# A change to a kernel

A Trainium2 kernel in raw Bass. Each change is traced through the code before it is run; then its result is given, and at the end why.

## The inputs

The reference program's inputs, by name, type and shape:

~~~text
x: float32 [4, 512, 128]
ctx_1024: float32 [4, 32, 128]
mask_SxS2_bk0: bool [512, 32]
g_xattn: float32 [2]
g_ffn: float32 [2]
L0_xattn_Wq: float32 [128, 128]
L0_xattn_Wkv: float32 [128, 256]
L0_ffn_Wr: float32 [8, 128]
L0_ffn_Wqkv: float32 [8, 128, 384]
L0_ffn_Wo: float32 [8, 128, 128]
L1_xattn_Wq: float32 [128, 128]
L1_xattn_Wk: float32 [128, 128]
L1_xattn_Wv: float32 [128, 128]
L1_xattn_Wo: float32 [128, 128]
L1_ffn_ln_gamma: float32 [128]
L1_ffn_ln_beta: float32 [128]
L1_ffn_router_w: float32 [8, 128]
L1_ffn_gate_up_w: float32 [8, 768, 128]
L1_ffn_down_w: float32 [8, 128, 384]
L1_ffn_shared_gate_up_w: float32 [256, 128]
L1_ffn_shared_down_w: float32 [128, 128]
~~~

## The kernel

This version passes the check below. Parts that the changes do not touch are left out, as marked.

~~~python
from contextlib import ExitStack
import numpy as np
import concourse.bass as bass
from concourse import mybir
F32 = mybir.dt.float32
F16 = mybir.dt.float16
BF16 = mybir.dt.bfloat16
I32 = mybir.dt.int32
U32 = mybir.dt.uint32
ALU = mybir.AluOpType
ACT = mybir.ActivationFunctionType
AX = mybir.AxisListType
ds = bass.ds
P = 128
B, S, D = 4, 512, 128
T = S // P
NT = B * T
KC = 32
E = 8
J = S // E
H = 16
HD = D // H
HC = P // KC
NC = H // HC
NROT = 64
FF = 384
FC = FF // P
NF = 2 * FC
WS = 256.0
TP = 2 * P
REG = B * S + TP
TILES = (2 * B * S + E * (TP - 1)) // TP
ROUNDS = -(-TILES // 4)
TTAB = 4 * ROUNDS + 8
PAY_W = D + 3
LN_EPS = 1e-5
TOPV = -3.0e38
NQ = 2 * D + D + 1
W_QK = 0
W_GU = W_QK + E * 2 * D
W_DN = W_GU + E * 2 * FF
W_SG = W_DN + E * FC * D
W_SD = W_SG + 2 * D
W_END = W_SD + D
CH = 512
CHUNKS = -(-W_END // CH)
SH = 2
EARLY = 12
AT_ONCE = 3
WLOAD = 4
WRING = 3 * WLOAD
NX = E * B // 2
TAB_BANK = (2, 6, 5, 7)
A_EVERY = 3
A_PE = {"xt": 6, "scores": 8, "et": 10, "mix": 12, "xt2": 21, "logits": 22}
A_ACT = {"norm": 2, "xt_out": 3, "exp": 6, "et_out": 7, "norm2": 15, "xt2_out": 18, "high": 61}
A_DVE = {"stats": -23, "shift": 13, "sum": 13, "add": 18, "logits_out": 41}
A_POOL = {"rstd": -44, "rstd2": 11, "low": 28}
X_EVERY = 3
X_PE = {"project": 0, "turn": 6, "scores": 6.5, "et": 11, "mix": 14}
X_ACT = {"rows": 2, "turn_out": 4.5, "exp": 6, "et_out": 10.5, "high": 15}
X_DVE = {"rotate": 0, "max": 6, "scale": 7, "low": 16}
C_EVERY = 1
C_PE = {"first_key": -5.25, "scatter": -5.2, "keys": -5.1, "xt": 0.5, "scores": 1.6, "et": 3, "pv": 4, "ot": 5.5, "w": 6, "turn": 9.1,
        "logits": 10.5, "rank": 11.4}
C_ACT = {"early_chunk": -4.9, "keys_out": -4.8, "last_key_out": -1.95, "first_norm": -1.9, "chunk": -1.15, "norm": 1.1, "xt_out": 1.8, "exp": 3.2, "e1t": 4.5, "ont": 6.5, "norm2": 8,
         "high": 8.6, "turn_out": 10.8, "exp_logits": 11.4}
C_DVE = {"residual": -4.8, "shift": 1.9, "over_sum": 4.4, "add": 6.3, "affine": 7.6, "low": 8.9,
         "shift_logits": 10.4, "route": 10.9, "slots": 12}
C_POOL = {"rstd": -4.6, "early_low": -5.3, "low": -0.9, "rstd2": 6.5, "send": 12.5, "send2": 16.1}
C_FIRST = 3
C_ID, C_HM, C_HR, C_S, C_STP, C_EREG, C_I8, C_P8, C_2T = 0, 128, 144, 160, 208, 256, 264, 272, 280
C_END = C_2T + NT
G_ID, G_IOTA, G_TRIG, G_COMB, G_TRI, G_ONE = 0, 128, 192, 704, 832, 960
G_END = 1088
def skewed(n, every, at):
    return [(stage, i) for _, i, stage in sorted((every * i + slot, i, stage) for stage, slot in at.items() for i in range(n))]
def build(nc, x_in, ctx_in, mask_in, gx_in, gf_in, wq0_in, wkv0_in, wr0_in, wv0_in, wo0_in, wk1_in,
          wq1_in, wv1_in, wo1_in, gamma_in, beta_in, router_in, wbig_in, c32_in, c16_in, cbf_in,
          pad_in, out):
    disp = nc.dram_tensor("dispatched_rows", ((E + 1) * REG, PAY_W), F32).ap()
    ytok = nc.dram_tensor("expert_rows", (2 * B * S, D), F32).ap()
# ... lines 83 to 85 left out
    with ExitStack() as ctx:
        def sb(name, shape, dt=F32):
            return ctx.enter_context(nc.sbuf_tensor(name, shape, dt))
        def sem(name):
            return ctx.enter_context(nc.semaphore(name))
        psum = ctx.enter_context(nc.psum_tensor("bank", [P, 8 * 512], F32))
        bank = [psum[:, i * 512:(i + 1) * 512] for i in range(8)]
        x = sb("x", [P, NT, D])
        c32 = sb("c32", [P, C_END])
        c16 = sb("c16", [P, G_END], F16)
        cbf = sb("cbf", [P, 2 * P], BF16)
        ident = c32[:, C_ID:C_ID + P]
        ident16 = c16[:, G_ID:G_ID + P]
        identbf = cbf[:, 0:P]
        causal = cbf[:, P:2 * P]
        tg = sb("tanh_gates", [P, 4])
        graw = sb("graw", [P, 4])
        st = sb("bn_raw", [P, NT, 6])
        mv = sb("mean_var", [P, NT, 2])
        ve = sb("var_eps", [P, NT])
        rstd = sb("rstd", [P, NT])
        nmr = sb("minus_mean_rstd", [P, NT])
        mhalf = sb("minus_half", [P, NT])
        ctxr = sb("ctx_t", [P, B, HC, KC])
        wq0 = sb("wq0", [P, D])
        wkv0 = sb("wkv0", [P, 2 * D])
        wr0 = sb("wr0", [P, E])
        region_w = sb("region_w", [P, 2 * E * D])
        wv0 = region_w[:, 0:E * D].rearrange("p (e d) -> p e d", d=D)
        wo0 = region_w[:, E * D:2 * E * D].rearrange("p (e d) -> p e d", d=D)
        qk = region_w[:, 0:8 * D].rearrange("p (q h d) -> p q h d", q=4, h=2)
        qkt = region_w[:, E * D:E * D + 8 * P].rearrange("p (q n) -> p q n", q=4)
        wk1 = sb("wk1", [P, D])
        wq1 = sb("wq1", [P, D])
        wv1 = sb("wv1", [P, D])
# ... lines 121 to 123 left out
        router = sb("router", [P, E])
        router16 = sb("router16", [P, 2, E], F16)
        mask8 = sb("mask8", [P, T, KC], mybir.dt.uint8)
        maskf = sb("maskf", [P, T, KC])
        maskbf = sb("mask_bias", [P, T, KC], BF16)
        anyk = sb("any_key", [P, T])
        k0t = sb("k0t", [P, B * KC])
        k1t = sb("k1t", [P, B, KC])
        wk0 = sb("wq_k0", [P, B, KC])
        v0 = sb("v0", [KC, B, D])
        vblk = sb("v_blocks", [P, B, H, HD + 1])
        wf = sb("w_scaled", [P, WRING * CH])
        wh = sb("w_high", [P, CHUNKS * CH], F16)
        wl = sb("w_low", [P, CHUNKS * CH], F16)
        vwh = sb("vwo_high", [P, E, D + 1], F16)
        vwl = sb("vwo_low", [P, E, D + 1], F16)
        xh = sb("x_hat", [P, NT, D])
        region_t = sb("region_t", [P, NT * PAY_W])
        xt = region_t[:, 0:B * S].rearrange("p (b s) -> p b s", b=B)
        tab = region_t[:, 0:E * 2 * D].rearrange("p (e h d) -> p e h d", e=E, h=2)
        pay = region_t[:, :].rearrange("p (n w) -> p n w", w=PAY_W)
        es = sb("cross_sub", [P, B, T, KC])
        nm = sb("neg_max", [P, B, T])
        zs = sb("z_sum", [P, B, T])
        rz = sb("r_z", [P, B, T])
        et0 = sb("cross_e_t", [KC, B, S])
        region_s = sb("region_s", [P, 2 * NT * D], F16)
        xs = region_s[:, :].rearrange("p (h n d) -> p h n d", h=2, n=NT)
        yh = region_s[:, 0:E // 2 * B * D].rearrange("p (g b d) -> p g b d", g=E // 2, b=B)
        yl = region_s[:, E // 2 * B * D:E * B * D].rearrange("p (g b d) -> p g b d", g=E // 2, b=B)
        lg = sb("logits0", [P, T, B, E])
        region_k = sb("region_k", [P, 4, S])
        work, sel = (region_k[0:B * E, i, :] for i in range(2))
        selt = sb("chosen_t", [P, P], F16)
        esl, etl = (region_k[:, i, :].rearrange("p (q n) -> p q n", q=4) for i in (1, 2))
        vv = xh
        rpa = region_k[:, 0, 0:4 * D].rearrange("p (q h d) -> p q h d", q=4, h=2)
        top8 = sb("top8", [B * E, 8])
        pos = sb("slot_of_token", [P, T, B, E])
        region_p = sb("region_p", [P, NT * E * J // 2])
        pick = region_p[:, :].bitcast(F16).rearrange("p (n c) -> p n c", n=NT)
        a1 = region_p[:, 0:B * H * KC].rearrange("p (b c) -> p b c", b=B)
        ntt = region_p[:, B * H * KC:2 * B * H * KC].bitcast(F16).rearrange("p (h n) -> p h n", h=2)
        region_q = sb("region_q", [P, NT * E * J // 2])
        pickt = region_q[:, :].bitcast(F16).rearrange("p (n g c) -> p n g c", n=NT, g=E // 2)
        vwf = region_q[:, 0:E * (D + 1)].rearrange("p (e d) -> p e d", e=E)
        yk = region_q[:, :].rearrange("p (n w) -> p n w", n=NT)
        region_x = sb("region_x", [P, 2 * E * B * J], F16)
        xg = region_x[:, :].rearrange("p (h e b j) -> p h e b j", h=2, e=E, b=B)
        trg = sb("trig_gathered", [P, E, B, J], F16)
        rpb = sb("rope_b", [P, 4, 2, NROT])
        lsl = sb("exp_neg_logit", [P, 4])
# ... lines 176 to 179 left out
        kbl = region_p[:, B * H * KC:2 * B * H * KC].rearrange("p (b c) -> p b c", b=B)
        vrep = es[:, :, :, :].rearrange("p b t k -> p b (t k)")
        e1 = region_k[:, 0:2, :]
        e1t = region_k[:, 2:4, :]
        xf = region_x[:, :].bitcast(F32)
        xtc = xf[:, 0:2 * P].rearrange("p (r n) -> p r n", r=2)
# ... lines 186 to 225 left out
        HB = 2 * FF
# ... lines 227 to 238 left out
        gates_loaded = sem("gates_loaded")
        c16_loaded = sem("c16_loaded")
        vo0_loaded = sem("vo0_loaded")
        layer1_loaded = sem("layer1_loaded")
        w_loaded = [sem(f"w_loaded{i}") for i in range(-(-CHUNKS // WLOAD))]
        stored = sem("stored")
        v_link = sem("v_link")
# ... lines 246 to 248 left out
        k0_out = sem("k0_out")
        v0_out = sem("v0_out")
        wqk0_made = sem("wqk0_made")
        wqk0_out = sem("wqk0_out")
        tanh_done = sem("tanh_done")
        pre0_stats = sem("pre0_stats")
        pre0_rstd = sem("pre0_rstd")
# ... lines 256 to 258 left out
        cross0_scores = sem("cross0_scores")
        cross0_shifted = sem("cross0_shifted")
        cross0_exp = sem("cross0_exp")
        cross0_exp_turned = sem("cross0_exp_turned")
        cross0_exp_out = sem("cross0_exp_out")
        cross0_mixed = sem("cross0_mixed")
        sel_stats = sem("sel_stats")
        sel_rstd = sem("sel_rstd")
        sel_normed = sem("sel_normed")
        sel_turned = sem("sel_turned")
        sel_turned_out = sem("sel_turned_out")
        sel_high = sem("sel_high")
        sel_low = sem("sel_low")
        sel_logits = sem("sel_logits")
        sel_logits_out = sem("sel_logits_out")
        w_high_done = sem("w_high_done")
        w_low_done = sem("w_low_done")
        vwo_made = sem("vwo_made")
        vwo_scaled = sem("vwo_scaled")
        vwo_split = sem("vwo_split")
        logit_rows = sem("logit_rows")
        slot_rows_made = sem("slot_rows_made")
        slot_rows_turned = sem("slot_rows_turned")
        chosen_out = sem("chosen_out")
        slots_counted = sem("slots_counted")
        one_hot_made = sem("one_hot_made")
        gathered = sem("gathered")
# ... lines 286 to 308 left out
        k1_out = sem("k1_out")
# ... lines 310 to 377 left out
        def wait(eng, s, v):
            if not isinstance(v, int) or v > 0:
                eng.wait_ge(s, v)
        block = ctx.enter_context(nc.Block())
        @block.sync
        def _(eng):
            eng.dma_start(x[:, 0:T, :], x_v[:, 0:T, :]).then_inc(x_loaded[0], 16)
            eng.dma_start(ctxr[:, :, :, :], ctx_in).then_inc(ctx_loaded, 16)
            eng.dma_start(wkv0[:, :], wkv0_in).then_inc(ctx_loaded, 16)
            eng.dma_start(wq0[:, :], wq0_in).then_inc(ctx_loaded, 16)
            for b in range(1, B):
                eng.dma_start(x[:, b * T:(b + 1) * T, :], x_v[:, b * T:(b + 1) * T, :]).then_inc(x_loaded[b], 16)
            eng.dma_start(graw[:, 0:2], gx_in.rearrange("(a n) -> a n", a=1).partition_broadcast(P)).then_inc(gates_loaded, 16)
            eng.dma_start(graw[:, 2:4], gf_in.rearrange("(a n) -> a n", a=1).partition_broadcast(P)).then_inc(gates_loaded, 16)
            eng.dma_start(wr0[:, :], wr0_in).then_inc(gates_loaded, 16)
            eng.dma_start(wv0, wv0_in).then_inc(vo0_loaded, 16)
            eng.dma_start(wo0, wo0_in).then_inc(vo0_loaded, 16)
            eng.dma_start(c16[:, :], c16_in).then_inc(c16_loaded, 16)
            eng.dma_start(cbf[:, :], cbf_in).then_inc(c16_loaded, 16)
            eng.dma_start(wk1[:, :], wk1_in).then_inc(layer1_loaded, 16)
            eng.dma_start(wq1[:, :], wq1_in).then_inc(layer1_loaded, 16)
            eng.dma_start(wv1[:, :], wv1_in).then_inc(layer1_loaded, 16)
# ... lines 400 to 432 left out
            for b in range(B):
                if b < B - 1:
                    eng.wait_ge(sum_done, b + 1)
                else:
                    eng.wait_ge(last_added, 2)
                eng.dma_start(out_v[:, b * T:(b + 1) * T, :], x[:, b * T:(b + 1) * T, :]).then_inc(stored, 16)
            eng.wait_ge(stored, 16 * B)
        @block.scalar
        def _(act):
            act.dma_start(c32[:, :], c32_in).then_inc(c32_loaded, 16)
            nc.scalar.preload_act_table(ACT.Exp)
            act.wait_ge(k0_made, 1)
            act.activation(k0t[:, :], bank[7][:, 0:B * KC], ACT.Copy).then_inc(k0_out, 1)
            act.wait_ge(wqk0_made, 1)
            act.activation(wk0[:, :, :].rearrange("p b k -> p (b k)"), bank[7][:, P:P + B * KC], ACT.Copy).then_inc(wqk0_out, 1)
            act.activation(v0[:, :, :].rearrange("p b k -> p (b k)"), bank[6][0:KC, :], ACT.Copy).then_inc(v0_out, 1)
            act.wait_ge(gates_loaded, 48)
            act.activation(tg[:, :], graw[:, :], ACT.Tanh).then_inc(tanh_done, 1)
            def normalise(b, ready, done):
                act.wait_ge(ready, b + 1)
                for t in range(b * T, (b + 1) * T):
                    last = act.activation(xh[:, t, :], x[:, t, :], ACT.Identity, bias=nmr[:, t:t + 1],
                                          scale=rstd[:, t:t + 1])
                last.then_inc(done, 1)
            def split_high(i):
                if i % WLOAD == 0:
                    act.wait_ge(w_loaded[i // WLOAD], 16)
                n = min(CH, W_END - i * CH)
                r = slice(i % WRING * CH, i % WRING * CH + n)
                act.activation(wf[:, r], wf[:, r], ACT.Copy, scale=WS).then_inc(a_link, 1)
                act.wait_ge(a_link, i + 1)
                act.activation(wh[:, i * CH:i * CH + n], wf[:, r], ACT.Copy).then_inc(w_high_done, 1)
            for stage, b in skewed(B, A_EVERY, A_ACT):
                if stage == "norm":
                    act.wait_ge(x_loaded[b], 16)
                    normalise(b, pre0_rstd, pre0_normed)
                elif stage == "norm2":
                    act.wait_ge(pre0_turned, b + 1)
                    normalise(b, sel_rstd, sel_normed)
                elif stage == "xt_out":
                    act.wait_ge(pre0_turned, b + 1)
                    act.activation(xt[:, b, :], bank[b % 2][:, :], ACT.Copy).then_inc(pre0_turned_out, 1)
                elif stage == "exp":
                    act.wait_ge(cross0_shifted, b + 1)
                    act.activation(es[:, b, :, :], es[:, b, :, :], ACT.Exp, scale=D ** -0.5).then_inc(cross0_exp, 1)
                elif stage == "et_out":
                    act.wait_ge(cross0_exp_turned, b + 1)
                    act.activation(et0[:, b, :], bank[3][0:KC, :], ACT.Copy).then_inc(cross0_exp_out, 1)
                elif stage == "high":
                    act.wait_ge(sel_normed, b + 1)
                    act.activation(xs[:, 0, b * T:(b + 1) * T, :], xh[:, b * T:(b + 1) * T, :], ACT.Copy).then_inc(sel_high, 1)
                elif stage == "xt2_out":
                    act.wait_ge(sel_turned, b + 1)
                    act.activation(xt[:, b, :], bank[b % 2][:, :], ACT.Copy).then_inc(sel_turned_out, 1)
            for i in range(AT_ONCE):
                split_high(i)
            for h in range(2):
                act.wait_ge(vwo_made, h + 1)
                act.activation(vwf[:, 4 * h:4 * h + 4, 0:D], bank[4 + h][:, :].rearrange("p (e d) -> p e d", d=D),
                               ACT.Copy, scale=WS).then_inc(vwo_scaled, 1)
            act.activation(vwf[:, :, D], wr0[:, :], ACT.Copy, scale=WS).then_inc(vwo_scaled, 1)
            act.wait_ge(vwo_scaled, 3)
            act.activation(vwh[:, :, :], vwf[:, :, :], ACT.Copy).then_inc(vwo_scaled, 1)
            act.wait_ge(kv1_made, 1)
            act.activation(k1t[:, :, :].rearrange("p b k -> p (b k)"), bank[2][:, 0:B * KC], ACT.Copy).then_inc(k1_out, 1)
            act.activation(vrep[:, :, :].rearrange("p b k -> p (b k)"), bank[3][:, :], ACT.Copy).then_inc(v1_out, 1)
            for i in range(AT_ONCE, EARLY):
                split_high(i)
            act.wait_ge(vwo_split, 1)
            for b in range(B):
                for t in range(T):
# ... lines 504 to 511 left out
            for q in range(2, 4):
                act.wait_ge(tables_made, q + 1)
                act.activation(tab[:, 2 * q:2 * q + 2, :, :].rearrange("p e h d -> p (e h d)"), bank[TAB_BANK[q]][:, :],
                               ACT.Copy, scale=1.0 / WS).then_inc(tables_out_late, 1)
            for stage, n in skewed(NX, X_EVERY, X_ACT):
                q = n % 4
                if stage == "rows":
# ... lines 519 to 523 left out
                    act.activation(vv[:, q, :], bank[n % 2][:, 2 * D:3 * D], ACT.Copy, scale=1.0 / WS)
                    act.activation(lsl[:, q:q + 1], bank[n % 2][:, 3 * D:3 * D + 1], ACT.Exp, scale=-1.0 / WS).then_inc(rows_out, 1)
                elif stage == "turn_out":
                    act.wait_ge(qk_turned, n + 1)
                    wait(act, slot_scores, n - 3)
                    act.activation(qkt[:, q, :], bank[2 + n % 2][:, 0:2 * P], ACT.Copy, scale=D ** -0.25).then_inc(qk_turned_out, 1)
                elif stage == "exp":
                    act.wait_ge(slot_max, n + 1)
# ... lines 532 to 542 left out
            for stage, t in skewed(NT, C_EVERY, C_ACT):
# ... lines 544 to 550 left out
                elif stage == "first_norm" and t == 0 or stage == "norm" and t % T == 0 and t > 0:
                    act.wait_ge(pre1_rstd, b + 1)
                    for u in range(t, t + T):
                        act.activation(xh[:, u, :], x[:, u, :], ACT.Identity, bias=nmr[:, u:u + 1],
                                       scale=rstd[:, u:u + 1]).then_inc(pre1_normed, 1)
                elif stage == "norm2" and t % T == T - 1:
                    normalise(b, ffn_rstd, ffn_normed)
# ... lines 558 to 565 left out
                elif stage == "exp":
                    act.wait_ge(cross1_shifted, t + 1)
                    act.activation(e1[:, t % 2, :], e1[:, t % 2, :], ACT.Exp, scale=HD ** -0.5).then_inc(cross1_exp, 1)
                elif stage == "xt_out":
                    act.wait_ge(pre1_turned, t + 1)
# ... lines 571 to 580 left out
                elif stage == "exp_logits" and t % T == T - 1:
                    act.wait_ge(route_shifted, b + 1)
                    act.activation(prob[:, b * T:(b + 1) * T, :], prob[:, b * T:(b + 1) * T, :], ACT.Exp,
                                   scale=1.0 / WS).then_inc(route_exp, 1)
            act.wait_ge(top2_difference, 1)
            act.activation(gexp[:, :], gexp[:, :], ACT.Exp).then_inc(top2_exp, 1)
            nc.scalar.preload_act_table(ACT.Silu)
            def shared_act(b0, b1):
                for b in range(b0, b1 + 1):
                    if b > b0:
                        act.wait_ge(sh_hidden, b)
                        act.activation(hsp[:, (b - 1) % 2, 0:S], hs[:, 2 + (b - 1) % 2, :], ACT.Copy).then_inc(sh_high, 1)
                    if b < b1:
                        act.wait_ge(sh_gate_up, 2 * b + 1)
                        wait(act, sh_hidden, b - 1)
                        act.activation(hs[:, b % 2, :], bank[2 * (b % 2)][:, :], ACT.Silu, scale=1.0 / WS).then_inc(sh_silu, 1)
            shared_act(0, SH)
            for s in range(-2, TILES):
# ... lines 599 to 607 left out
                if 0 <= s + 1 < TILES:
                    act.wait_ge(gate_made, s + 2)
                    wait(act, hidden_done, s)
                    act.activation(sil[:, 1 - v, :], gu_ps[1 - v][:, 0:HB], ACT.Silu, scale=1.0 / WS).then_inc(silu_done, 1)
            act.wait_ge(hidden_low, TILES)
            act.wait_ge(down_made, TILES)
# ... lines 614 to 616 left out
            for c in range(2):
                for t in range((B - 1) * T, NT):
                    last = act.activation(yk[:, t, c * D:(c + 1) * D], yk[:, t, c * D:(c + 1) * D], ACT.Copy,
                                          scale=gate[:, t, c:c + 1])
                last.then_inc(last_gated, 1)
        @block.gpsimd
        def _(pool):
            links = [0]
            def link(ins):
                links[0] += 1
                ins.then_inc(g_link, 1)
                pool.wait_ge(g_link, links[0])
            def bcp(ap, n):
                p, a = ap.shape
                return ap.rearrange("p (a o) -> p a o", o=1).to_broadcast((p, a, n))
            link(pool.memset(mhalf[:, :], -0.5))
            def rstd_of(b, ready, done):
                n = slice(b * T, (b + 1) * T)
                pool.wait_ge(ready, b + 1)
                pool.tensor_scalar(nmr[:, n], mv[:, n, 0], -1.0, 0.0, ALU.mult, ALU.add)
                link(pool.tensor_scalar(ve[:, n], mv[:, n, 1], LN_EPS, 1.0, ALU.add, ALU.mult))
                link(pool.tensor_tensor(rstd[:, n], ve[:, n], mhalf[:, n], ALU.pow))
                pool.tensor_tensor(nmr[:, n], nmr[:, n], rstd[:, n], ALU.mult).then_inc(done, 1)
            def split_low(i):
                pool.wait_ge(w_high_done, i + 1)
                n = min(CH, W_END - i * CH)
                r = slice(i % WRING * CH, i % WRING * CH + n)
                c = slice(i * CH, i * CH + n)
                pool.tensor_tensor(wl[:, c], wf[:, r], wh[:, c], ALU.subtract).then_inc(w_low_done, 1)
            for stage, b in skewed(B, A_EVERY, A_POOL):
                n = slice(b * T, (b + 1) * T)
                if stage == "rstd":
                    rstd_of(b, pre0_stats, pre0_rstd)
                elif stage == "rstd2":
                    rstd_of(b, sel_stats, sel_rstd)
                elif stage == "low":
                    pool.wait_ge(sel_high, b + 1)
# ... lines 654 to 657 left out
            for i in range(AT_ONCE):
                split_low(i)
            pool.wait_ge(vwo_scaled, 4)
            pool.tensor_tensor(vwl[:, :, :], vwf[:, :, :], vwh[:, :, :], ALU.subtract).then_inc(vwo_split, 1)
            for i in range(AT_ONCE, EARLY):
                split_low(i)
# ... lines 664 to 674 left out
            pool.wait_ge(one_hot_turned, NT)
            pool.wait_ge(k1_out, 1)
            for b in range(B):
                pool.tensor_tensor(kbl[:, b, :].rearrange("p (h k) -> p h k", k=KC),
                                   k1t[:, b, :].rearrange("p (a k) -> p a k", a=1).to_broadcast((P, H, KC)),
                                   bcp(c32[:, C_HM:C_HM + H], KC), ALU.mult).then_inc(k_blocks_done, 1)
            def send_rows(b, tiles_of_b):
                for t in tiles_of_b:
                    for c in range(2):
                        pool.indirect_dma_start(disp, bass.IndirectOffsetOnAxis(slot[:, b * T + t, c:c + 1].bitcast(U32), 0),
                                                pay[:, b * T + t, :], None).then_inc(sent, 16)
# ... lines 686 to 715 left out
        def _(dve):
            links = [0]
            def link(ins):
                links[0] += 1
                ins.then_inc(v_link, 1)
                dve.wait_ge(v_link, links[0])
            def norm_stats(b, done):
                for t in range(b * T, (b + 1) * T):
                    last = dve.bn_stats(st[:, t, :], x[:, t, :])
                link(last)
                for t in range(b * T, (b + 1) * T):
                    last = dve.bn_aggr(mv[:, t, :], st[:, t, :])
                last.then_inc(done, 1)
            def bc(ap, n):
                p, a = ap.shape
                return ap.rearrange("p (a o) -> p a o", o=1).to_broadcast((p, a, n))
            for stage, b in skewed(B, A_EVERY, A_DVE):
                if stage == "stats":
                    dve.wait_ge(x_loaded[b], 16)
                    norm_stats(b, pre0_stats)
                elif stage == "shift":
                    s3 = bank[2][:, 0:T * KC].rearrange("p (t k) -> p t k", k=KC)
                    dve.wait_ge(cross0_scores, b + 1)
                    link(dve.tensor_reduce(nm[:, b, :], s3, AX.X, ALU.max, negate=True))
                    dve.tensor_tensor(es[:, b, :, :], s3, bc(nm[:, b, :], KC), ALU.add).then_inc(cross0_shifted, 1)
                elif stage == "sum":
                    dve.wait_ge(cross0_exp, b + 1)
                    link(dve.tensor_reduce(zs[:, b, :], es[:, b, :, :], AX.X, ALU.add))
                    link(dve.reciprocal(rz[:, b, :], zs[:, b, :]))
                    if b == 0:
                        dve.wait_ge(tanh_done, 1)
                    link(dve.tensor_scalar(rz[:, b, :], rz[:, b, :], tg[:, 0:1], None, ALU.mult))
                elif stage == "add":
                    dve.wait_ge(cross0_mixed, b + 1)
                    for t in range(T):
                        last = dve.scalar_tensor_tensor(x[:, b * T + t, :], bank[4 + b % 2][:, t * D:(t + 1) * D],
                                                        rz[:, b, t:t + 1], x[:, b * T + t, :], ALU.mult, ALU.add)
                    link(last)
                    norm_stats(b, sel_stats)
                elif stage == "logits_out":
                    dve.wait_ge(sel_logits, b + 1)
                    dve.tensor_copy(lg[:, :, b, :], bank[6][:, 0:T * E].rearrange("p (t e) -> p t e", e=E)).then_inc(sel_logits_out, 1)
            dve.wait_ge(logit_rows, 1)
            for r in range(J // 8):
                src = work if r else bank[0][0:B * E, :]
                link(dve.max(top8[:, :], src))
                link(dve.match_replace(work, top8[:, :], src, TOPV))
            dve.tensor_scalar(sel, work, TOPV, None, ALU.is_equal).then_inc(slot_rows_made, 1)
            dve.wait_ge(slot_rows_turned, 1)
            dve.tensor_copy(selt[:, :], bank[1][:, 0:P]).then_inc(chosen_out, 1)
            dve.wait_ge(slots_counted, 1)
            link(dve.scalar_tensor_tensor(pos[:, :, :, :].rearrange("p t b e -> p (t b e)"), bank[1][:, P:2 * P], 1.0, selt[:, :],
                                          ALU.add, ALU.mult))
            iota = c16[:, G_IOTA:G_IOTA + J].rearrange("p (a j) -> p a j", a=1).to_broadcast((P, E, J))
            dve.wait_ge(c16_loaded, 32)
            for b in range(B):
                for t in range(T):
# ... lines 773 to 780 left out
            for q in range(2):
                dve.wait_ge(tables_made, q + 1)
                dve.tensor_scalar(tab[:, 2 * q:2 * q + 2, :, :].rearrange("p e h d -> p (e h d)"), bank[TAB_BANK[q]][:, :],
                                  1.0 / WS, None, ALU.mult).then_inc(tables_out, 1)
            dve.wait_ge(tables_out, 2)
            half = NROT // 2
# ... lines 787 to 791 left out
                    def table(c0, w):
                        return tab[:, e:e + 1, h, c0:c0 + w].to_broadcast((P, 2, w))
# ... lines 794 to 915 left out
            def over_tiles(v):
                return v.rearrange("p (a e) -> p a e", a=1).to_broadcast((P, TTAB, E))
# ... lines 918 to 952 left out
            def slot_dest(n):
                dve.wait_ge(rows_loaded[n % 4], n // 4 * 16 + 16)
                dve.scalar_tensor_tensor(dst[:, n, :], xd[:, n % 4, :, D + 1], te[:, n:n + 1], xd[:, n % 4, :, D],
                                         ALU.is_equal, ALU.add).then_inc(dest_ready, 1)
            slot_dest(0)
            slot_dest(1)
            for s in range(TILES + 2):
# ... lines 960 to 968 left out
                if 0 <= s - 2:
                    n = s - 2
                    dve.wait_ge(down_made, n + 1)
                    wait(dve, rows_sent[n % 4], n // 4 * 32)
                    dve.tensor_scalar(yv[n % 4], bank[7][:, 0:TP], 1.0 / WS, None, ALU.mult).then_inc(rows_ready, 1)
                if s < TILES:
                    dve.wait_ge(hidden_high, s + 1)
# ... lines 976 to 979 left out
            link(dve.reciprocal(gden[:, :], gden[:, :]))
            dve.tensor_scalar(gate[:, :, 0], gden[:, :], tg[:, 3:4], None, ALU.mult)
            dve.scalar_tensor_tensor(gate[:, :, 1], gexp[:, :], tg[:, 3:4], gden[:, :], ALU.mult, ALU.mult).then_inc(gates_done, 1)
            dve.wait_ge(gates_done, 1)
            shared_dve(SH, B)
# ... lines 985 to 994 left out
        def _(pe):
            def mm(o, l, r, start=True, stop=True):
                return pe.matmul(o, l, r, start=start, stop=stop)
            pe.wait_ge(ctx_loaded, 48)
            ctxt = ctxr[:, :, 0, :]
            mm(bank[7][:, 0:B * KC], wkv0[:, 0:D], ctxt).then_inc(k0_made, 1)
            for b in range(B):
                mm(bank[6][0:KC, b * D:(b + 1) * D], ctxr[:, b, 0, :], wkv0[:, D:2 * D])
            pe.wait_ge(k0_out, 1)
            mm(bank[7][:, P:P + B * KC], wq0[:, :], k0t[:, :]).then_inc(wqk0_made, 1)
            for stage, b in skewed(B, A_EVERY, A_PE):
                n0 = b * T
                if stage == "xt":
                    pe.wait_ge(pre0_normed, b + 1)
                    pe.wait_ge(c32_loaded, 16)
                    if b >= 2:
                        pe.wait_ge(pre0_turned_out, b - 1)
                    for t in range(T):
                        last = pe.transpose(bank[b % 2][:, t * P:(t + 1) * P], xh[:, n0 + t, :], ident)
                    last.then_inc(pre0_turned, 1)
                elif stage == "scores":
                    pe.wait_ge(pre0_turned_out, b + 1)
                    pe.wait_ge(wqk0_out, 1)
                    if b >= 1:
                        pe.wait_ge(cross0_shifted, b)
                    for t in range(T):
                        last = mm(bank[2][:, t * KC:(t + 1) * KC], xt[:, b, t * P:(t + 1) * P], wk0[:, b, :])
                    last.then_inc(cross0_scores, 1)
                elif stage == "et":
                    pe.wait_ge(cross0_exp, b + 1)
                    if b >= 1:
                        pe.wait_ge(cross0_exp_out, b)
                    for t in range(T):
                        last = pe.transpose(bank[3][0:KC, t * P:(t + 1) * P], es[:, b, t, :], ident)
                    last.then_inc(cross0_exp_turned, 1)
                elif stage == "mix":
                    pe.wait_ge(cross0_exp_out, b + 1)
                    pe.wait_ge(v0_out, 1)
                    if b >= 2:
                        pe.wait_ge(sel_stats, b - 1)
                    for t in range(T):
                        last = mm(bank[4 + b % 2][:, t * D:(t + 1) * D], et0[:, b, t * P:(t + 1) * P], v0[:, b, :])
                    last.then_inc(cross0_mixed, 1)
                elif stage == "xt2":
                    pe.wait_ge(sel_normed, b + 1)
                    pe.wait_ge(pre0_turned_out, min(b + 3, B))
                    if b >= 2:
                        pe.wait_ge(sel_turned_out, b - 1)
                    for t in range(T):
                        last = pe.transpose(bank[b % 2][:, t * P:(t + 1) * P], xh[:, n0 + t, :], ident)
                    last.then_inc(sel_turned, 1)
                elif stage == "logits":
                    pe.wait_ge(sel_turned_out, b + 1)
                    pe.wait_ge(gates_loaded, 48)
                    if b >= 1:
                        pe.wait_ge(sel_logits_out, b)
                    for t in range(T):
                        last = mm(bank[6][:, t * E:(t + 1) * E], xt[:, b, t * P:(t + 1) * P], wr0[:, :])
                    last.then_inc(sel_logits, 1)
            pe.wait_ge(sel_logits_out, B)
            for t in range(T):
                last = pe.transpose(bank[0][0:B * E, t * P:(t + 1) * P], lg[:, t, :, :].rearrange("p b e -> p (b e)"), ident)
            last.then_inc(logit_rows, 1)
            pe.wait_ge(vo0_loaded, 32)
            for e in range(E):
                last = mm(bank[4 + e // 4][:, (e % 4) * D:(e % 4 + 1) * D], wv0[:, e, :], wo0[:, e, :])
                if e % 4 == 3:
                    last.then_inc(vwo_made, 1)
            pe.wait_ge(layer1_loaded, 128)
            mm(bank[2][:, 0:B * KC], wk1[:, :], ctxt)
            for b in range(B):
                last = mm(bank[3][:, b * D:(b + 1) * D], ctxr[:, b, :, :].rearrange("p r k -> p (r k)"), wv1[:, :])
            last.then_inc(kv1_made, 1)
            pe.wait_ge(slot_rows_made, 1)
            for t in range(T):
                last = pe.transpose(bank[1][:, t * B * E:(t + 1) * B * E], sel[:, t * P:(t + 1) * P], ident[0:B * E, 0:B * E])
            last.then_inc(slot_rows_turned, 1)
            pe.wait_ge(c16_loaded, 32)
            pe.wait_ge(chosen_out, 1)
            tri, one = c16[:, G_TRI:G_TRI + P], c16[:, G_ONE:G_ONE + P]
            for t in range(T):
                o = bank[1][:, P + t * B * E:P + (t + 1) * B * E]
# ... lines 1077 to 1080 left out
            pe.wait_ge(sel_low, B)
            pe.wait_ge(vwo_scaled, 3)
            pe.wait_ge(v1_out, 1)
            for b in range(B):
# ... lines 1085 to 1112 left out
            for stage, n in skewed(NX, X_EVERY, X_PE):
# ... lines 1114 to 1139 left out
                elif stage == "et":
                    pe.wait_ge(slot_scaled, n + 1)
                    pe.transpose(bank[4 + n % 2][:, P:2 * P], esl[:, q, :], ident).then_inc(slot_exp_turned, 1)
                elif stage == "mix":
                    g = n // 4
# ... lines 1145 to 1154 left out
            for stage, t in skewed(NT, C_EVERY, C_PE):
# ... lines 1156 to 1175 left out
                elif stage == "ot":
                    pe.wait_ge(cross1_over_sum, t + 1)
                    wait(pe, cross1_turned_out, t)
                    pe.transpose(bank[4][:, 0:P], on[:, t % 2, :], ident).then_inc(cross1_turned, 1)
                elif stage == "pv":
                    pe.wait_ge(cross1_exp_out, t + 1)
# ... lines 1182 to 1199 left out
                elif stage == "xt":
                    pe.wait_ge(pre1_normed, t + 1)
                    wait(pe, pre1_turned_out, t)
                    pe.transpose(bank[0][:, 0:P], xh[:, t, :], ident).then_inc(pre1_turned, 1)
                elif stage == "turn" and t % T == T - 1:
                    wait(pe, slots_ready, b)
# ... lines 1206 to 1259 left out
            def load_window(i):
                pe.reg_load(window, te_i[0:1, ds(i, 1)])
            def experts():
                word = pe.snap(window, min_val=0, max_val=8 ** 8 - 1)
                return [(word >> (3 * j)) & (E - 1) for j in range(8)]
            gu_w = [w[:, W_GU:W_DN].rearrange("p (e n) -> p e n", e=E) for w in (wh, wl)]
            dn_w = [w[:, W_DN:W_SG].rearrange("p (e n) -> p e n", e=E) for w in (wh, wl)]
            def turn(n):
                pe.wait_ge(rows_loaded[n % 4], n // 4 * 16 + 16)
                wait(pe, rows_turned_out, n)
                for k in range(2):
                    for h in range(2):
                        w = xd[:, n % 4, h, k * (D // 2):(k + 1) * (D // 2)].bitcast(F16)
                        last = pe.transpose(xt_ps[:, k * TP + h * P:k * TP + (h + 1) * P], w, ident16)
                last.then_inc(rows_turned, 1)
# ... lines 1275 to 1366 left out
    ctxt = a["ctx_1024"].transpose(2, 0, 1)
# ... lines 1368 to 1382 left out
def kernel(**inputs):
    import concourse.bacc as bacc
    from concourse.bass_utils import run_bass_kernel_spmd
    nc = bacc.Bacc("TRN2", target_bir_lowering=False, num_devices=1)
    arrays, args = {}, []
    for n, v in enumerate(laid_out(inputs)):
        v = np.ascontiguousarray(v)
        arrays[f"in{n}"] = v
        args.append(nc.dram_tensor(f"in{n}", v.shape, mybir.dt.from_np(v.dtype), kind="ExternalInput").ap())
    args.append(nc.dram_tensor("out", (B, S, D), F32, kind="ExternalOutput").ap())
    build(nc, *args)
    return run_bass_kernel_spmd(nc, [arrays], core_ids=[0]).results[0]["out"]
~~~

## The check

Each version is built for the chip and then run in the instruction-level simulator with its race detector on. The run must end, and the outputs must be finite and agree with the reference within bounds. A version can fail by a data race, a semaphore race, a deadlock, NaN or inf, wrong values, a read of memory that it has not written, or a refusal by the build. The simulator fills memory that was never written with NaN and refuses most reads of bytes that still belong to an earlier tile.

## Change 1, to the kernel above

~~~diff
--- before.py
+++ after.py
@@ -54,7 +54,7 @@
 A_EVERY = 3
 A_PE = {"xt": 6, "scores": 8, "et": 10, "mix": 12, "xt2": 21, "logits": 22}
 A_ACT = {"norm": 2, "xt_out": 3, "exp": 6, "et_out": 7, "norm2": 15, "xt2_out": 18, "high": 61}
-A_DVE = {"stats": -23, "shift": 13, "sum": 13, "add": 18, "logits_out": 41}
+A_DVE = {"stats": -23, "shift": 13, "sum": 13, "add": 18}
 A_POOL = {"rstd": -44, "rstd2": 11, "low": 28}
 X_EVERY = 3
 X_PE = {"project": 0, "turn": 6, "scores": 6.5, "et": 11, "mix": 14}
@@ -109,7 +109,7 @@
         ctxr = sb("ctx_t", [P, B, HC, KC])
         wq0 = sb("wq0", [P, D])
         wkv0 = sb("wkv0", [P, 2 * D])
-        wr0 = sb("wr0", [P, E])
+        wr0 = sb("wr0", [P, KC])
         region_w = sb("region_w", [P, 2 * E * D])
         wv0 = region_w[:, 0:E * D].rearrange("p (e d) -> p e d", d=D)
         wo0 = region_w[:, E * D:2 * E * D].rearrange("p (e d) -> p e d", d=D)
@@ -130,7 +130,7 @@
         k0t = sb("k0t", [P, B * KC])
         k1t = sb("k1t", [P, B, KC])
         wk0 = sb("wq_k0", [P, B, KC])
-        v0 = sb("v0", [KC, B, D])
+        v0 = sb("v0", [P, B, D])
         vblk = sb("v_blocks", [P, B, H, HD + 1])
         wf = sb("w_scaled", [P, WRING * CH])
         wh = sb("w_high", [P, CHUNKS * CH], F16)
@@ -146,19 +146,19 @@
         nm = sb("neg_max", [P, B, T])
         zs = sb("z_sum", [P, B, T])
         rz = sb("r_z", [P, B, T])
-        et0 = sb("cross_e_t", [KC, B, S])
+        et0 = sb("cross_e_t", [P, B, P])
         region_s = sb("region_s", [P, 2 * NT * D], F16)
         xs = region_s[:, :].rearrange("p (h n d) -> p h n d", h=2, n=NT)
         yh = region_s[:, 0:E // 2 * B * D].rearrange("p (g b d) -> p g b d", g=E // 2, b=B)
         yl = region_s[:, E // 2 * B * D:E * B * D].rearrange("p (g b d) -> p g b d", g=E // 2, b=B)
-        lg = sb("logits0", [P, T, B, E])
         region_k = sb("region_k", [P, 4, S])
-        work, sel = (region_k[0:B * E, i, :] for i in range(2))
+        work = region_k[:, 0, :]
+        sel = region_k[:, 1, :].bitcast(F16)[:, 0:S]
         selt = sb("chosen_t", [P, P], F16)
         esl, etl = (region_k[:, i, :].rearrange("p (q n) -> p q n", q=4) for i in (1, 2))
         vv = xh
         rpa = region_k[:, 0, 0:4 * D].rearrange("p (q h d) -> p q h d", q=4, h=2)
-        top8 = sb("top8", [B * E, 8])
+        top8 = sb("top8", [P, 8])
         pos = sb("slot_of_token", [P, T, B, E])
         region_p = sb("region_p", [P, NT * E * J // 2])
         pick = region_p[:, :].bitcast(F16).rearrange("p (n c) -> p n c", n=NT)
@@ -270,13 +270,12 @@
         sel_high = sem("sel_high")
         sel_low = sem("sel_low")
         sel_logits = sem("sel_logits")
-        sel_logits_out = sem("sel_logits_out")
+        router_padded = sem("router_padded")
         w_high_done = sem("w_high_done")
         w_low_done = sem("w_low_done")
         vwo_made = sem("vwo_made")
         vwo_scaled = sem("vwo_scaled")
         vwo_split = sem("vwo_split")
-        logit_rows = sem("logit_rows")
         slot_rows_made = sem("slot_rows_made")
         slot_rows_turned = sem("slot_rows_turned")
         chosen_out = sem("chosen_out")
@@ -389,7 +388,7 @@
                 eng.dma_start(x[:, b * T:(b + 1) * T, :], x_v[:, b * T:(b + 1) * T, :]).then_inc(x_loaded[b], 16)
             eng.dma_start(graw[:, 0:2], gx_in.rearrange("(a n) -> a n", a=1).partition_broadcast(P)).then_inc(gates_loaded, 16)
             eng.dma_start(graw[:, 2:4], gf_in.rearrange("(a n) -> a n", a=1).partition_broadcast(P)).then_inc(gates_loaded, 16)
-            eng.dma_start(wr0[:, :], wr0_in).then_inc(gates_loaded, 16)
+            eng.dma_start(wr0[:, 0:E], wr0_in).then_inc(gates_loaded, 16)
             eng.dma_start(wv0, wv0_in).then_inc(vo0_loaded, 16)
             eng.dma_start(wo0, wo0_in).then_inc(vo0_loaded, 16)
             eng.dma_start(c16[:, :], c16_in).then_inc(c16_loaded, 16)
@@ -443,11 +442,6 @@
             nc.scalar.preload_act_table(ACT.Exp)
             act.wait_ge(k0_made, 1)
             act.activation(k0t[:, :], bank[7][:, 0:B * KC], ACT.Copy).then_inc(k0_out, 1)
-            act.wait_ge(wqk0_made, 1)
-            act.activation(wk0[:, :, :].rearrange("p b k -> p (b k)"), bank[7][:, P:P + B * KC], ACT.Copy).then_inc(wqk0_out, 1)
-            act.activation(v0[:, :, :].rearrange("p b k -> p (b k)"), bank[6][0:KC, :], ACT.Copy).then_inc(v0_out, 1)
-            act.wait_ge(gates_loaded, 48)
-            act.activation(tg[:, :], graw[:, :], ACT.Tanh).then_inc(tanh_done, 1)
             def normalise(b, ready, done):
                 act.wait_ge(ready, b + 1)
                 for t in range(b * T, (b + 1) * T):
@@ -466,18 +460,26 @@
                 if stage == "norm":
                     act.wait_ge(x_loaded[b], 16)
                     normalise(b, pre0_rstd, pre0_normed)
+                    if b == 0:
+                        act.wait_ge(wqk0_made, 1)
+                        act.activation(wk0[:, :, :].rearrange("p b k -> p (b k)"), bank[7][:, P:P + B * KC],
+                                       ACT.Copy).then_inc(wqk0_out, 1)
+                        act.activation(v0[:, :, :].rearrange("p b k -> p (b k)"), bank[6][:, :], ACT.Copy).then_inc(v0_out, 1)
                 elif stage == "norm2":
                     act.wait_ge(pre0_turned, b + 1)
                     normalise(b, sel_rstd, sel_normed)
                 elif stage == "xt_out":
                     act.wait_ge(pre0_turned, b + 1)
                     act.activation(xt[:, b, :], bank[b % 2][:, :], ACT.Copy).then_inc(pre0_turned_out, 1)
+                    if b == 0:
+                        act.wait_ge(gates_loaded, 48)
+                        act.activation(tg[:, :], graw[:, :], ACT.Tanh).then_inc(tanh_done, 1)
                 elif stage == "exp":
                     act.wait_ge(cross0_shifted, b + 1)
                     act.activation(es[:, b, :, :], es[:, b, :, :], ACT.Exp, scale=D ** -0.5).then_inc(cross0_exp, 1)
                 elif stage == "et_out":
                     act.wait_ge(cross0_exp_turned, b + 1)
-                    act.activation(et0[:, b, :], bank[3][0:KC, :], ACT.Copy).then_inc(cross0_exp_out, 1)
+                    act.activation(et0[:, b, :], bank[3][:, 0:P], ACT.Copy).then_inc(cross0_exp_out, 1)
                 elif stage == "high":
                     act.wait_ge(sel_normed, b + 1)
                     act.activation(xs[:, 0, b * T:(b + 1) * T, :], xh[:, b * T:(b + 1) * T, :], ACT.Copy).then_inc(sel_high, 1)
@@ -490,7 +492,7 @@
                 act.wait_ge(vwo_made, h + 1)
                 act.activation(vwf[:, 4 * h:4 * h + 4, 0:D], bank[4 + h][:, :].rearrange("p (e d) -> p e d", d=D),
                                ACT.Copy, scale=WS).then_inc(vwo_scaled, 1)
-            act.activation(vwf[:, :, D], wr0[:, :], ACT.Copy, scale=WS).then_inc(vwo_scaled, 1)
+            act.activation(vwf[:, :, D], wr0[:, 0:E], ACT.Copy, scale=WS).then_inc(vwo_scaled, 1)
             act.wait_ge(vwo_scaled, 3)
             act.activation(vwh[:, :, :], vwf[:, :, :], ACT.Copy).then_inc(vwo_scaled, 1)
             act.wait_ge(kv1_made, 1)
@@ -629,6 +631,7 @@
             def bcp(ap, n):
                 p, a = ap.shape
                 return ap.rearrange("p (a o) -> p a o", o=1).to_broadcast((p, a, n))
+            pool.memset(wr0[:, E:KC], 0.0).then_inc(router_padded, 1)
             link(pool.memset(mhalf[:, :], -0.5))
             def rstd_of(b, ready, done):
                 n = slice(b * T, (b + 1) * T)
@@ -748,16 +751,13 @@
                 elif stage == "add":
                     dve.wait_ge(cross0_mixed, b + 1)
                     for t in range(T):
-                        last = dve.scalar_tensor_tensor(x[:, b * T + t, :], bank[4 + b % 2][:, t * D:(t + 1) * D],
+                        last = dve.scalar_tensor_tensor(x[:, b * T + t, :], bank[4 + t][:, 0:D],
                                                         rz[:, b, t:t + 1], x[:, b * T + t, :], ALU.mult, ALU.add)
                     link(last)
                     norm_stats(b, sel_stats)
-                elif stage == "logits_out":
-                    dve.wait_ge(sel_logits, b + 1)
-                    dve.tensor_copy(lg[:, :, b, :], bank[6][:, 0:T * E].rearrange("p (t e) -> p t e", e=E)).then_inc(sel_logits_out, 1)
-            dve.wait_ge(logit_rows, 1)
+            dve.wait_ge(sel_logits, B)
             for r in range(J // 8):
-                src = work if r else bank[0][0:B * E, :]
+                src = work if r else bank[2][:, :]
                 link(dve.max(top8[:, :], src))
                 link(dve.match_replace(work, top8[:, :], src, TOPV))
             dve.tensor_scalar(sel, work, TOPV, None, ALU.is_equal).then_inc(slot_rows_made, 1)
@@ -999,7 +999,7 @@
             ctxt = ctxr[:, :, 0, :]
             mm(bank[7][:, 0:B * KC], wkv0[:, 0:D], ctxt).then_inc(k0_made, 1)
             for b in range(B):
-                mm(bank[6][0:KC, b * D:(b + 1) * D], ctxr[:, b, 0, :], wkv0[:, D:2 * D])
+                mm(bank[6][:, b * D:(b + 1) * D], ctxr[:, b, :, :].rearrange("p r k -> p (r k)"), wkv0[:, D:2 * D])
             pe.wait_ge(k0_out, 1)
             mm(bank[7][:, P:P + B * KC], wq0[:, :], k0t[:, :]).then_inc(wqk0_made, 1)
             for stage, b in skewed(B, A_EVERY, A_PE):
@@ -1024,16 +1024,16 @@
                     pe.wait_ge(cross0_exp, b + 1)
                     if b >= 1:
                         pe.wait_ge(cross0_exp_out, b)
-                    for t in range(T):
-                        last = pe.transpose(bank[3][0:KC, t * P:(t + 1) * P], es[:, b, t, :], ident)
-                    last.then_inc(cross0_exp_turned, 1)
+                    pe.transpose(bank[3][:, 0:P], es[:, b, :, :].rearrange("p t k -> p (t k)"), ident).then_inc(cross0_exp_turned, 1)
                 elif stage == "mix":
                     pe.wait_ge(cross0_exp_out, b + 1)
                     pe.wait_ge(v0_out, 1)
-                    if b >= 2:
-                        pe.wait_ge(sel_stats, b - 1)
+                    pe.wait_ge(wqk0_out, 1)
+                    if b >= 1:
+                        pe.wait_ge(sel_stats, b)
                     for t in range(T):
-                        last = mm(bank[4 + b % 2][:, t * D:(t + 1) * D], et0[:, b, t * P:(t + 1) * P], v0[:, b, :])
+                        k = slice(t * KC, (t + 1) * KC)
+                        last = mm(bank[4 + t][:, 0:D], et0[k, b, :], v0[k, b, :])
                     last.then_inc(cross0_mixed, 1)
                 elif stage == "xt2":
                     pe.wait_ge(sel_normed, b + 1)
@@ -1046,15 +1046,9 @@
                 elif stage == "logits":
                     pe.wait_ge(sel_turned_out, b + 1)
                     pe.wait_ge(gates_loaded, 48)
-                    if b >= 1:
-                        pe.wait_ge(sel_logits_out, b)
-                    for t in range(T):
-                        last = mm(bank[6][:, t * E:(t + 1) * E], xt[:, b, t * P:(t + 1) * P], wr0[:, :])
-                    last.then_inc(sel_logits, 1)
-            pe.wait_ge(sel_logits_out, B)
-            for t in range(T):
-                last = pe.transpose(bank[0][0:B * E, t * P:(t + 1) * P], lg[:, t, :, :].rearrange("p b e -> p (b e)"), ident)
-            last.then_inc(logit_rows, 1)
+                    pe.wait_ge(router_padded, 1)
+                    pe.wait_ge(cross0_shifted, B)
+                    mm(bank[2][b * KC:(b + 1) * KC, :], wr0[:, :], xt[:, b, :]).then_inc(sel_logits, 1)
             pe.wait_ge(vo0_loaded, 32)
             for e in range(E):
                 last = mm(bank[4 + e // 4][:, (e % 4) * D:(e % 4 + 1) * D], wv0[:, e, :], wo0[:, e, :])
@@ -1065,9 +1059,11 @@
             for b in range(B):
                 last = mm(bank[3][:, b * D:(b + 1) * D], ctxr[:, b, :, :].rearrange("p r k -> p (r k)"), wv1[:, :])
             last.then_inc(kv1_made, 1)
+            pe.wait_ge(c16_loaded, 32)
             pe.wait_ge(slot_rows_made, 1)
             for t in range(T):
-                last = pe.transpose(bank[1][:, t * B * E:(t + 1) * B * E], sel[:, t * P:(t + 1) * P], ident[0:B * E, 0:B * E])
+                last = mm(bank[1][:, t * B * E:(t + 1) * B * E], sel[:, t * P:(t + 1) * P],
+                          ident16.rearrange("p (b k) -> p b k", b=B)[:, :, 0:E])
             last.then_inc(slot_rows_turned, 1)
             pe.wait_ge(c16_loaded, 32)
             pe.wait_ge(chosen_out, 1)
~~~

### Trace

1. Hunks in the diff's order.
- `A_DVE` loses `logits_out`.
- `wr0` grows to [P, 32]. `v0` becomes [P, B, D]. `et0` becomes [P, B, P].
- `lg` goes. `work` is `region_k[:, 0, :]`, `sel` is an F16 view of `region_k[:, 1, :]`, and `top8` is [P, 8].
- Semaphores `sel_logits_out` and `logit_rows` go; `router_padded` comes.
- The router DMA fills `wr0[:, 0:E]`.
- ACT: the `wk0`/`v0` evacuations move behind norm 0, and Tanh behind xt_out 0. `et_out` reads `bank[3][:, 0:P]`. `vwf` reads `wr0[:, 0:E]`.
- Pool: a memset of `wr0[:, E:KC]`.
- DVE: "add" reads `bank[4 + t][:, 0:D]`. The selection waits `sel_logits >= B` and reads `bank[2][:, :]`.
- PE: `v0` on 128 rows in bank 6, one transpose per batch in "et", a row-tiled "mix" in banks 4 to 7, logits into quadrants of bank 2, no turn into bank 0, and the chosen rows turned by an F16 matmul.

2. Replicated `v0`. `ctxr[:, b, :, :]` flattened has HC*KC = 4*32 = 128 columns, so bank 6 gets [128, 128] per b, 512 columns in all. The rows repeat only if `ctx_in` repeats over r; `laid_out` is left out. The same flattened view already feeds `wv1` for `vrep`, and all four slots are filled by the ctx DMA. `v0_out` follows `wqk0_made`, whose matmul is issued after the four bank-6 matmuls, and matmuls complete in program order. The read is ordered.

3. Exp transpose. `es[:, b]` is [P, T*KC] = [128, 128]. The output row t*32+k holds token p of tile t. `et0[k, b, :]` with k = 0:32, 32:64, 64:96, 96:128 is the stationary [32, 128], and `v0[k, b, :]` starts on the same partitions. Values match the old mix.

4. Could the four row tiles collide in PSUM? The Trainium skill's PSUM page forbids different row tiles in one bank at once. Here t=0..3 go to banks 4, 5, 6, 7, one each. Banks 6 and 7 were read by ACT for `v0` and `wk0`; mix waits `v0_out` and `wqk0_out`. Batch b waits `sel_stats >= b`, which follows add b-1 on DVE through `link(last)`. No collision there.

5. Deadlock by the new `sel_stats` wait? PE order by slot: scores1 11, mix0 12, xt of batch 2 12, et1 13, scores2 14, mix1 15, xt of batch 3 15, et2 16, scores3 17, mix2 18, et3 19, xt2_0 21, mix3 21, logits0 22. DVE: shift0/sum0 13, shift1/sum1 16, add0 18, shift2/sum2 19, add1 21, shift3/sum3 22, add2 24, add3 27.
- mix1 needs add0, behind shift1 (scores1, issued) and sum1 (exp1, ACT slot 9).
- mix2 needs add1, behind shift2 (scores2, issued) and sum2 (exp2, ACT 12).
- mix3 needs add2, behind shift3 (scores3, 17) and sum3 (exp3, ACT 15, behind norm2_0, which needs only add0).
- ACT xt2_out0 at 18 needs xt2_0, behind mix2 and et3; et3 needs exp3 and et_out2, both earlier on ACT.
The loops all advance.

6. Moved ACT work. norm 0 needs only x and `pre0_rstd`. `wqk0_made` needs `k0_out`, which is still ahead of the loop. scores0 waits `wqk0_out`, posted inside norm 0. Tanh precedes sum0's wait without depending on it. No cycle.

7. Router padding. The memset writes columns 8:32 and the DMA columns 0:8; they are disjoint. PE waits `gates_loaded >= 48` and `router_padded >= 1`, so every stationary column is written. Pool writes SBUF only, which is legal.

8. Logits. `mm(bank[2][b * KC:(b + 1) * KC, :], wr0[:, :], xt[:, b, :])` has K=128, M=32, N=512, one bank. Start partitions are 0, 32, 64, 96, and each `start` clears only its own quadrant. It waits `cross0_shifted >= 4`, so the DVE reads of scores in bank 2 are over. After b=3 all 128 partitions are written; the padding rows are 0.

9. Selection. J//8 = 8 rounds. At r=0 both `dve.max(top8[:, :], src)` and `dve.match_replace(work, top8[:, :], src, TOPV)` read `bank[2][:, :]`, that is all 512 columns; later rounds read `work`. Shapes agree: 128 by 512, with 8 maxima.

10. Turning. `sel` [128 rows, 128 tokens] F16 against `ident16` viewed [P, 4, 32] cut to 0:8 gives 32 columns in (b, e) order, row b*32+e. That matches `pos` [T, B, E]. Both operands are F16, and `c16_loaded >= 32` now stands before it. `sel` is written before `slot_rows_made`.

11. Who next writes bank 2 after the logits, and what holds it back? Before the change the selection read bank 0, and bank 2 was free for layer 1's keys. Now PE issues, after logits 3:
- `pe.wait_ge(vo0_loaded, 32)`, eight matmuls into banks 4 and 5;
- `pe.wait_ge(layer1_loaded, 128)`;
- `mm(bank[2][:, 0:B * KC], wk1[:, :], ctxt)`, columns 0:128 on all 128 partitions.
`pe.wait_ge(slot_rows_made, 1)` stands only after kv1. `vo0_loaded` and `layer1_loaded` are DMA counts; the printed loads carry no DVE wait, while part of the layer-1 loads is left out. None of the PE waits between logits 3 and this matmul is a DVE semaphore posted after the selection's reads; the last DVE progress implied is sel_stats 4.

12. Followed on both queues: DVE starts on `sel_logits = 4`, reading 512 columns twice in linked instructions. On PE the same moment is followed by eight N=128 matmuls, then the write to columns 0:128 of bank 2. No semaphore path leads from the r=0 `max` or `match_replace` to that write. A write and a read of the same bytes by two engines are unordered, and they lie in the same bank and quadrants, which is also the PSUM collision condition. If the write lands early, it also replaces logits of tokens 0..127, so selection would be wrong too.

13. The removed waits confirm it: the dropped `logit_rows` transpose had put the data in bank 0, which nothing on PE rewrites before `slot_rows_made`. Bank 2 got no replacement guard.

14. Remaining places. vwo into banks 4 and 5 comes after add 3, through sel_stats 4, sel_normed 4, sel_turned_out 4. ACT's read `bank[2][:, 0:B * KC]` waits `kv1_made`. Bank 1's turn follows xt2_out 3. The first and the last hold; ACT's read is ordered only behind the key matmul, not after the selection's reads.

15. Weighing. Layouts, row tiling, padding and the wait loops stand up. The fault found is the layer-1 key matmul writing bank 2 while the expert-choice selection may still be reading it, missing on every schedule the printed lines allow. Wrong values are a possible consequence, but a race detector would meet the unordered pair first. The forecast is a data race on PSUM bank 2.

Verdict before the run: it fails with a data race (chance of passing: 4 in 100).

### Result

The version failed with a data race.

~~~text
PsumBankConflict: PSUM bank conflict (core 0): DVE READ(bank) and the earlier PE WRITE(bank) both use PSUM bank 2, partitions 0-31, and nothing orders them: the earlier instruction is PE instruction #87 and engine DVE is only synchronized with PE instructions through #78.
Prior Instruction I-3551 :  PE Matmult wait:S[layer1_loaded]>=128 out=[dt.float32@bank_set+1024:[[4096, 128], [1, 128]]] in=[dt.float32@ctx_t_set:[[512, 128], [128, 4], [1, 32]], dt.float32@wk1_set:[[128, 128], [1, 128]]] start_tensor_calc=True stop_tensor_calc=True tile_size=(128, 128) tile_position=(0, 0) 
Current Instruction I-2265 : DVE Max wait:S[sel_logits]>=4 out=[dt.float32@top8_set:[[8, 128], [1, 8]]] in=[dt.float32@bank_set+1024:[[4096, 128], [1, 512]]]  update:S[v_link]++1
~~~

## Trying a fix

Steps 11 and 12 found it: PE #87 is the `wk1` matmul, and DVE's first `Max` on bank 2 knows PE only through #78, the last logits matmul. The keys need a bank outside the selection's reads; bank 7 is idle, and ACT's `k1t` read must follow.

~~~diff
--- before.py
+++ after.py
@@ -497,5 +497,5 @@
             act.activation(vwh[:, :, :], vwf[:, :, :], ACT.Copy).then_inc(vwo_scaled, 1)
             act.wait_ge(kv1_made, 1)
-            act.activation(k1t[:, :, :].rearrange("p b k -> p (b k)"), bank[2][:, 0:B * KC], ACT.Copy).then_inc(k1_out, 1)
+            act.activation(k1t[:, :, :].rearrange("p b k -> p (b k)"), bank[7][:, 0:B * KC], ACT.Copy).then_inc(k1_out, 1)
             act.activation(vrep[:, :, :].rearrange("p b k -> p (b k)"), bank[3][:, :], ACT.Copy).then_inc(v1_out, 1)
             for i in range(AT_ONCE, EARLY):
@@ -1056,5 +1056,5 @@
                     last.then_inc(vwo_made, 1)
             pe.wait_ge(layer1_loaded, 128)
-            mm(bank[2][:, 0:B * KC], wk1[:, :], ctxt)
+            mm(bank[7][:, 0:B * KC], wk1[:, :], ctxt)
             for b in range(B):
                 last = mm(bank[3][:, b * D:(b + 1) * D], ctxr[:, b, :, :].rearrange("p r k -> p (r k)"), wv1[:, :])
~~~

The last mix's reads of bank 7 end before `sel_stats` reaches 4, which the last logits matmul implies. ACT reads the keys before `v1_out`, and PE waits for that before its gathers and tables. Bank 2 stays with the selection until `slot_rows_made`. No count or space changes. The remaining risk is a left-out use of bank 7, or a fault in the selection or the F16 turn that the early stop hid. Chance of passing: 88 in 100.

The patched version passed the check.

The pass confirms that the keys in bank 7 no longer meet the selection's reads; the patched version was not run on a chip. The patch cures the fault and gives up no part of the change. The forecast's "last mix's reads of bank 7" are DVE's reads in "add"; the mix writes there. Moving `pe.wait_ge(slot_rows_made, 1)` before the key matmul would also order the key write after the selection's reads; that was not run. Some users of bank 7 may stand in left-out lines, so its freedom there rests on the pass in the simulator.

## Why change 1 failed

The rule that decides the case is the Trainium skill's PSUM page: TensorE and VectorE must not use one bank and quadrant at once, so a semaphore has to order them. Before the change the selection read `bank[0][0:B * E, :]`, which kept it clear of the keys.

A chip can be harmed too (not run): the overlap raises `PSUM_COLLISION` and colliding reads mostly get wrong data. An early key write also overwrites logit columns 0:128.

The trace in hindsight. The forecast before the run was right, and steps 11 and 12 decided it.

Step 5 is wrong to say that norm2_0 "needs only add0"; the code also has `act.wait_ge(pre0_turned, b + 1)` and a `sel_rstd` wait served by Pool. Neither makes a cycle.

Step 2 leaves the repeated context rows to `laid_out`, which is left out. The patched version keeps them, so its pass settles that doubt for the simulator only. Step 11 leaves part of the layer-1 loads open; the failed run settles that, since its message shows the key matmul running before the first `Max`, so no load held it back until the selection had read.

To carry over. When a change moves a result into another PSUM bank, find the next access to that bank and its quadrants on every other engine's queue, and check that a chain of waits orders it after the new reader's last read, not merely after some earlier or unrelated event.
